# A change to a kernel

A Trainium2 kernel in Tile. Each change is traced through the code before it is run; then its result is given, and at the end why.

## The inputs

From the reference program:

~~~python
kernel_name = 'mk_hybrid_d1_jaxref_r8_c8e238'
~~~

The reference program's inputs, by name, type and shape:

~~~text
L0_attn_a_x: float32 [4, 512, 256]
L0_attn_a_W_Q: float32 [16, 256, 128]
L0_attn_a_W_K: float32 [16, 256, 128]
L0_attn_a_W_V: float32 [16, 256, 128]
L0_attn_a_W_O: float32 [16, 128, 256]
L0_attn_a_b_Q: float32 [16, 128]
L0_attn_a_b_K: float32 [16, 128]
L0_attn_a_b_V: float32 [16, 128]
L0_attn_a_b_O: float32 [256]
L0_attn_b_Wqa: float32 [256, 64]
L0_attn_b_Wqb: float32 [64, 3072]
L0_attn_b_Wkva: float32 [256, 128]
L0_attn_b_Wkvb: float32 [64, 4096]
L0_attn_b_Wout: float32 [2048, 256]
L0_ffn_conv_w: float32 [256, 2]
L0_ffn_Wq: float32 [256, 128]
L0_ffn_Wk: float32 [256, 128]
L0_ffn_Wv: float32 [256, 256]
L0_ffn_Wg: float32 [256, 256]
L0_ffn_router_w: float32 [16, 16, 2]
L0_ffn_Wout: float32 [256, 256]
~~~

## The kernel

This version passes the check below. Parts that the changes do not touch are left out, as marked.

~~~python
import math
from contextlib import ExitStack
import numpy as np
import concourse.bass as bass
import concourse.tile as tile
from concourse import mybir
from concourse._compat import with_exitstack
from concourse.masks import make_causal_mask, make_identity
F32 = mybir.dt.float32
AF = mybir.ActivationFunctionType
ALU = mybir.AluOpType
AX = mybir.AxisListType
PSUM = bass.MemoryType.PSUM
P = 128
B, S, D = 4, 512, 256
NT = S // P
DC = D // P
H = 16
DH = 128
RANK = 64
NOPE, ROPE, VDIM = 128, 64, 128
QHEAD = NOPE + ROPE
HDK, HDV = 8, 16
DK, DV = 128, 256
NIN = 2 * DK + 2 * DV + H
EPS = 1e-5
MASK = -1e30
@with_exitstack
def network(ctx: ExitStack, tc: tile.TileContext, ins: dict, out: bass.AP):
    nc = tc.nc
    const = ctx.enter_context(tc.tile_pool(name="const", bufs=1))
    xpool = ctx.enter_context(tc.tile_pool(name="x", bufs=1))
    xtpool = ctx.enter_context(tc.tile_pool(name="xT", bufs=6))
    lnpool = ctx.enter_context(tc.tile_pool(name="ln", bufs=2))
    psum = ctx.enter_context(tc.tile_pool(name="psum", bufs=1, space=PSUM))
    def ps_sc():
        return psum.tile([P, 512], F32, tag="sc", name="ps_sc", bufs=3)
    def ps_tp():
        return psum.tile([P, 512], F32, tag="tp", name="ps_tp", bufs=2)
    def ps_mm():
        return psum.tile([P, 512], F32, tag="mm", name="ps_mm", bufs=3)
    turn = [0]
    def evict(dst, src):
        turn[0] ^= 1
        if turn[0]:
            nc.vector.tensor_copy(dst, src)
        else:
            nc.scalar.copy(dst, src)
    x = [
        [xpool.tile([P, D], F32, tag=f"x{b}_{t}", name=f"x{b}_{t}") for t in range(NT)]
        for b in range(B)
    ]
    def load_x(b):
        for t in range(NT):
            nc.sync.dma_start(x[b][t], ins["x"][b, t * P : (t + 1) * P, :])
    load_x(0)
    ident = const.tile([P, P], F32, name="ident")
    make_identity(nc, ident)
    causal = const.tile([P, P], F32, name="causal")
    make_causal_mask(nc, causal, MASK)
    eps = const.tile([P, 1], F32, name="eps")
    nc.gpsimd.memset(eps, EPS)
    def layernorm_T(tiles, places):
        n = len(tiles)
        stats = lnpool.tile([P, n, 6], F32, name="stats")
        mv = lnpool.tile([P, n, 2], F32, name="mv")
        for i, xt in enumerate(tiles):
            nc.vector.bn_stats(stats[:, i, :], xt)
            nc.vector.bn_aggr(mv[:, i, :], stats[:, i, :])
        std = lnpool.tile([P, n], F32, name="std")
        nc.scalar.activation(std, mv[:, :, 1], AF.Sqrt, bias=eps, scale=1.0)
        rstd = lnpool.tile([P, n], F32, name="rstd")
        nc.vector.reciprocal(rstd, std)
        for i, (xt, place) in enumerate(zip(tiles, places)):
            xn = lnpool.tile([P, D], F32, name="xn")
            nc.vector.tensor_scalar(
                xn, xt, mv[:, i, 0:1], rstd[:, i : i + 1], ALU.subtract, ALU.mult
            )
            pt = ps_tp()
            for c in range(DC):
                nc.tensor.transpose(pt[:, c * P : (c + 1) * P], xn[:, c * P : (c + 1) * P], ident)
            evict(place, pt[:, : DC * P].rearrange("p (c s) -> p c s", c=DC))
    def new_xT():
        return xtpool.tile([P, DC, S], F32, tag="xT", name="xT")
    def xT_of_batch(b):
        xT = new_xT()
        layernorm_T(x[b], [xT[:, :, t * P : (t + 1) * P] for t in range(NT)])
        return xT
    Q = 32
    NQ = P // Q
    NB = NT * (NT + 1) // 2
    first_block = [k * NT - k * (k - 1) // 2 for k in range(NT)]
    def attend_scores(pool, mask, kT, qT, between):
        pr = pool.tile([P, NT, S], F32, tag="probs", name="probs", bufs=2)
        nmax = pool.tile([P, NT], F32, tag="nmax", name="nmax", bufs=4)
        total = pool.tile([P, NT], F32, tag="total", name="total", bufs=4)
        for t in range(NT):
            n = (t + 1) * P
            ps = ps_sc()
            nc.tensor.matmul(
                ps[:, :n], lhsT=qT[:, t * P : (t + 1) * P], rhs=kT[:, :n], start=True, stop=True
            )
            nc.vector.tensor_tensor_reduce(
                ps[:, :n], ps[:, :n], mask[:, S - n :], -1.0, 3.0e38, ALU.add, ALU.min, nmax[:, t : t + 1]
            )
            nc.scalar.activation(
                pr[:, t, :n],
                ps[:, :n],
                AF.Exp,
                bias=nmax[:, t : t + 1],
                scale=-1.0,
                accum_out=total[:, t : t + 1],
            )
            between(t)
        inv = pool.tile([P, NT], F32, tag="inv", name="inv", bufs=4)
        nc.vector.reciprocal(inv, total)
        for t in range(NT):
            n = (t + 1) * P
            nc.gpsimd.tensor_scalar(pr[:, t, :n], pr[:, t, :n], inv[:, t : t + 1], 1.0, ALU.mult, ALU.mult)
        return pr
    def turn_squares(pr, sq, k):
        f, n = first_block[k], NT - k
        nc.vector.transpose(
            sq[:, :, f : f + n, :].rearrange("p j t b -> p t j b"),
            pr[:, k:, k * P : (k + 1) * P].rearrange("p t (j b) -> p t j b", b=Q),
        )
    def carry_squares(pT, sq):
        for i in range(NQ):
            for j in range(NQ):
                nc.sync.dma_start(pT[j * Q : (j + 1) * Q, i], sq[i * Q : (i + 1) * Q, j])
    def attend_values(pT, values):
        pz = ps_mm()
        z = pz.rearrange("p (i t b) -> p i t b", i=NQ, t=NT)
        for k in range(NT):
            f, n = first_block[k], NT - k
            nc.tensor.matmul(
                z[:, :, k:, :],
                lhsT=values[k],
                rhs=pT[:, :, f : f + n, :],
                start=(k == 0),
                stop=(k == NT - 1),
            )
        return pz
    def attention_full():
        HG = 4
        with tc.tile_pool(name="aw", bufs=1) as wp, tc.tile_pool(name="a", bufs=2) as ap:
            wq = [wp.tile([P, DC, HG * DH], F32, name=f"wq{g}", tag=f"wq{g}") for g in range(H // HG)]
            wk = [wp.tile([P, DC, HG * DH], F32, name=f"wk{g}", tag=f"wk{g}") for g in range(H // HG)]
            wv = [wp.tile([P, DC, HG * DH], F32, name=f"wv{g}", tag=f"wv{g}") for g in range(H // HG)]
            bias = wp.tile([P, 3, H], F32, name="bias")
            bo = wp.tile([P, D], F32, name="bo")
            wo = wp.tile([P, H, D], F32, name="wo")
            nc.sync.dma_start(bias, ins["a_b"])
            for g in range(H // HG):
                for w, name in ((wq, "a_wq"), (wk, "a_wk"), (wv, "a_wv")):
                    nc.sync.dma_start(w[g], ins[name][:, :, g * HG * DH : (g + 1) * HG * DH])
                if g == 0:
                    nc.sync.dma_start(bo, ins["a_bo"].partition_broadcast(P))
                    for b in range(1, B):
                        load_x(b)
            nc.sync.dma_start(wo, ins["a_wo"])
            mask = wp.tile([P, S], F32, name="mask_a")
            nc.gpsimd.memset(mask[:, : S - P], 0.0)
            nc.vector.tensor_copy(mask[:, S - P :], causal)
            scale = 1.0 / math.sqrt(DH)
            bq = wp.tile([P, H], F32, name="bq")
            nc.vector.tensor_scalar(bq, bias[:, 0, :], scale, None, ALU.mult)
            xTs = {}
            def start(b):
                xTs[b] = xT_of_batch(b)
                for t in range(NT):
                    nc.gpsimd.tensor_tensor(x[b][t], x[b][t], bo, ALU.add)
            start(0)
            start(1)
            values = {}
            def project(b, h):
                xT = xTs[b]
                g, j = divmod(h, HG)
                if j == 0:
                    v = ap.tile([P, NT, HG * DH], F32, tag="v", name="v")
                    for t in range(NT):
                        pv = ps_mm()
                        for c in range(DC):
                            nc.tensor.matmul(
                                pv,
                                lhsT=xT[:, c, t * P : (t + 1) * P],
                                rhs=wv[g][:, c, :],
                                start=(c == 0),
                                stop=(c == DC - 1),
                            )
                        evict(v[:, t, :], pv)
                    values[b, g] = v
                qT = ap.tile([P, S], F32, tag="qT", name="qT", bufs=2)
                kT = ap.tile([P, S], F32, tag="kT", name="kT", bufs=2)
                for w, dst in ((wq, qT), (wk, kT)):
                    ps = ps_mm()
                    for c in range(DC):
                        nc.tensor.matmul(
                            ps,
                            lhsT=w[g][:, c, j * DH : (j + 1) * DH],
                            rhs=xT[:, c, :],
                            start=(c == 0),
                            stop=(c == DC - 1),
                        )
                    if dst is qT:
                        nc.scalar.activation(qT, ps, AF.Identity, bias=bq[:, h : h + 1], scale=scale)
                    else:
                        nc.vector.tensor_scalar(kT, ps, bias[:, 1, h : h + 1], None, ALU.add)
                return qT, kT
            heads = {}
            def finish(b, h, pT):
                g, j = divmod(h, HG)
                v = values[b, g]
                pz = attend_values(pT, [v[:, k, j * DH : (j + 1) * DH] for k in range(NT)])
                zT = ap.tile([P, NT, NQ, Q], F32, tag="zT", name="zT", bufs=10)
                nc.vector.tensor_scalar(
                    zT.rearrange("p t i b -> p i t b"),
                    pz.rearrange("p (i t b) -> p i t b", i=NQ, t=NT),
                    bias[:, 2, h : h + 1],
                    None,
                    ALU.add,
                )
                heads[h] = zT
                if h % HO == HO - 1:
                    for t in range(NT):
                        po = ps_mm()
                        for i in range(h + 1 - HO, h + 1):
                            nc.tensor.matmul(
                                po[:, :D],
                                lhsT=heads[i][:, t].rearrange("p i b -> p (i b)"),
                                rhs=wo[:, i, :],
                                start=(i % HO == 0),
                                stop=(i == h),
                            )
                        nc.vector.tensor_tensor(x[b][t], x[b][t], po[:, :D], ALU.add)
                if h == H - 1:
                    done.append(xT_of_batch(b))
            HO = 8
            done = []
            units = [(b, h) for b in range(B) for h in range(H)]
            n = len(units)
            projected = {0: project(*units[0])}
            probs, turned = {}, {}
            for i in range(n + 2):
                if i + 1 < n:
                    projected[i + 1] = project(*units[i + 1])
                sq = None
                if 0 < i <= n:
                    sq = ap.tile([P, NQ, NB, Q], F32, tag="squares", name="squares", bufs=2)
                    last = probs.pop(i - 1)
                def between(k):
                    if sq is not None:
                        turn_squares(last, sq, k)
                if i < n:
                    qT, kT = projected.pop(i)
                    probs[i] = attend_scores(ap, mask, kT, qT, between)
                else:
                    for k in range(NT):
                        between(k)
                if sq is not None:
                    turned[i - 1] = ap.tile([P, NQ, NB, Q], F32, tag="probsT", name="probsT", bufs=3)
                    carry_squares(turned[i - 1], sq)
                if i > 1:
                    finish(*units[i - 2], turned.pop(i - 2))
                if i < n and units[i][1] == H // 2 and units[i][0] + 2 < B:
                    start(units[i][0] + 2)
        return done
    fw = {}
    def gated_weights():
        w_in = const.tile([P, DC, NIN], F32, name="w_in")
        nc.sync.dma_start(w_in[:, :, : NIN - H], ins["f_in"])
        w_out = const.tile([P, DC, D], F32, name="w_out")
        nc.sync.dma_start(w_out, ins["f_out"])
        conv = const.tile([P, DC, 2], F32, name="conv")
        nc.sync.dma_start(conv, ins["f_conv"])
        rot = const.tile([P, 2, B - 1, HDK // 2], F32, name="rot")
        nc.sync.dma_start(rot, ins["c_rot"].partition_broadcast(P))
        with tc.tile_pool(name="fprep", bufs=1) as pp:
            wvT = pp.tile([P, DC, D], F32, name="wvT")
            nc.sync.dma_start(wvT, ins["f_wvT"])
            rw = pp.tile([P, DC, 2], F32, name="rw")
            nc.sync.dma_start(rw, ins["f_router"])
            diff = pp.tile([P, DC], F32, name="diff")
            nc.vector.tensor_tensor(diff, rw[:, :, 0], rw[:, :, 1], ALU.subtract)
            per_head = pp.tile([P, DC, H], F32, name="per_head")
            nc.gpsimd.memset(per_head, 1.0)
            nc.gpsimd.affine_select(
                per_head, per_head, [[P, DC], [-HDV, H]], ALU.is_ge, 0.0, base=0, channel_multiplier=1
            )
            nc.gpsimd.affine_select(
                per_head, per_head, [[-P, DC], [HDV, H]], ALU.is_ge, 0.0, base=HDV - 1, channel_multiplier=-1
            )
            for c in range(DC):
                nc.vector.tensor_scalar(
                    per_head[:, c, :], per_head[:, c, :], diff[:, c : c + 1], None, ALU.mult
                )
            for d in range(DC):
                ps = ps_mm()
                for c in range(DC):
                    nc.tensor.matmul(
                        ps[:, :H],
                        lhsT=wvT[:, c, d * P : (d + 1) * P],
                        rhs=per_head[:, c, :],
                        start=(c == 0),
                        stop=(c == DC - 1),
                    )
                nc.vector.tensor_copy(w_in[:, d, NIN - H :], ps[:, :H])
        fw.update(w_in=w_in, w_out=w_out, conv=conv, rot=rot)
    def gated(xTs, after):
        w_in, w_out, conv, rot = fw["w_in"], fw["w_out"], fw["conv"], fw["rot"]
        with tc.tile_pool(name="f", bufs=2) as fp, tc.tile_pool(name="cx", bufs=B) as cp:
            cxs = []
            for l in range(B):
                cx = cp.tile([P, DC, S], F32, tag="cx", name="cx")
                for c in range(DC):
                    nc.vector.tensor_scalar(cx[:, c, :], xTs[l][:, c, :], conv[:, c, 1:2], None, ALU.mult)
                    if l:
                        nc.vector.scalar_tensor_tensor(
                            cx[:, c, :], xTs[l - 1][:, c, :], conv[:, c, 0:1], cx[:, c, :], ALU.mult, ALU.add
                        )
                nc.scalar.activation(cx, cx, AF.Silu)
                cxs.append(cx)
            def project(t):
                qkv = fp.tile([P, B, 512], F32, tag="qkv", name="qkv")
                gate = fp.tile([P, B, DV], F32, tag="gate", name="gate")
                dl = fp.tile([P, B, H], F32, tag="dl", name="dl")
                for l in range(B):
                    pa, pb = ps_sc(), ps_mm()
                    for ps, lo, hi in ((pa, 0, 512), (pb, 512, NIN)):
                        for c in range(DC):
                            nc.tensor.matmul(
                                ps[:, : hi - lo],
                                lhsT=cxs[l][:, c, t * P : (t + 1) * P],
                                rhs=w_in[:, c, lo:hi],
                                start=(c == 0),
                                stop=(c == DC - 1),
                            )
                    nc.scalar.activation(qkv[:, l, :DK], pa[:, :DK], AF.Silu)
                    nc.scalar.copy(qkv[:, l, DK:], pa[:, DK:])
                    nc.scalar.activation(gate[:, l, :], pb[:, :DV], AF.Silu)
                    nc.vector.tensor_copy(dl[:, l, :], pb[:, DV : DV + H])
                return qkv, gate, dl
            def rotate(qkv):
                n = B - 1
# ... lines 345 to 350 left out
                tmp = [fp.tile(part, F32, tag=f"rot{i}", name=f"rot{i}", bufs=1) for i in range(4)]
                for dst, a, b in ((0, lo, cos), (1, hi, sin), (2, hi, cos), (3, lo, sin)):
                    nc.gpsimd.tensor_tensor(tmp[dst], a, b, ALU.mult)
                nc.gpsimd.tensor_tensor(lo, tmp[0], tmp[1], ALU.subtract)
                nc.gpsimd.tensor_tensor(hi, tmp[2], tmp[3], ALU.add)
            first = [0, 4, 7, 9]
            NP = 10
            def weigh(dl):
                r = fp.tile([P, B, H], F32, tag="r", name="r")
                nc.vector.tensor_scalar(r, dl, -(2.0**-25), None, ALU.is_ge)
                e = fp.tile([P, NP, H], F32, tag="e", name="e")
                for m in range(B):
                    n = B - m
                    nc.vector.tensor_tensor(
                        e[:, first[m] : first[m] + n, :],
                        r[:, m:, :],
                        r[:, m : m + 1, :].to_broadcast([P, n, H]),
                        ALU.is_equal,
                    )
                count = fp.tile([P, B, H], F32, tag="count", name="count")
                nc.vector.tensor_copy(count, e[:, 0:B, :])
                for m in range(1, B):
                    nc.vector.tensor_tensor(
                        count[:, m:, :], count[:, m:, :], e[:, first[m] : first[m] + B - m, :], ALU.add
                    )
                score = fp.tile([P, B, H], F32, tag="score", name="score")
                nc.vector.scalar_tensor_tensor(score, dl, -1.0, dl, ALU.mult, ALU.max)
                nc.scalar.activation(score, score, AF.Sigmoid)
                coef = fp.tile([P, B, H], F32, tag="coef", name="coef")
                nc.vector.reciprocal(coef, count)
                nc.vector.scalar_tensor_tensor(coef, coef, HDK**-0.5, score, ALU.mult, ALU.mult)
                for m in range(B):
                    pair = e[:, first[m] : first[m] + B - m, :]
                    nc.vector.tensor_tensor(pair, pair, coef[:, m:, :], ALU.mult)
                return e
            def mix(qkv, gate, e):
                prod = fp.tile([P, NP, DK], F32, tag="prod", name="prod", bufs=1)
                for m in range(B):
                    n = B - m
                    nc.vector.tensor_tensor(
                        prod[:, first[m] : first[m] + n, :],
                        qkv[:, m:, :DK],
                        qkv[:, m : m + 1, DK : 2 * DK].to_broadcast([P, n, DK]),
                        ALU.mult,
                    )
                a = fp.tile([P, NP, H], F32, tag="a", name="a")
                nc.vector.tensor_reduce(
                    a, prod.rearrange("p n (h d) -> p n h d", d=HDK), AX.X, ALU.add
                )
                nc.vector.tensor_tensor(a, a, e, ALU.mult)
                o = fp.tile([P, B, DV], F32, tag="o", name="o")
                for m in range(B):
                    n = B - m
                    dst = o if m == 0 else fp.tile([P, n, DV], F32, tag="part", name="part")
                    nc.vector.tensor_tensor(
                        dst.rearrange("p n (h d) -> p n h d", d=HDV),
                        qkv[:, m : m + 1, 2 * DK :]
                        .rearrange("p n (h d) -> p n h d", d=HDV)
                        .to_broadcast([P, n, H, HDV]),
                        a[:, first[m] : first[m] + n, :].unsqueeze(3).to_broadcast([P, n, H, HDV]),
                        ALU.mult,
                    )
                    if m:
                        nc.vector.tensor_tensor(o[:, m:, :], o[:, m:, :], dst, ALU.add)
                og = o.rearrange("p l (h d) -> p (l h) d", d=HDV)
                mean = fp.tile([P, B * H], F32, tag="mean", name="mean")
                nc.vector.tensor_reduce(mean, og, AX.X, ALU.add)
                nc.vector.tensor_scalar(mean, mean, 1.0 / HDV, None, ALU.mult)
                nc.vector.tensor_tensor(
                    og, og, mean.unsqueeze(2).to_broadcast([P, B * H, HDV]), ALU.subtract
                )
                sq = fp.tile([P, B * H, HDV], F32, tag="sq", name="sq", bufs=1)
                nc.scalar.activation(sq, og, AF.Square)
                var = fp.tile([P, B * H], F32, tag="var", name="var")
                nc.vector.tensor_reduce(var, sq, AX.X, ALU.add)
                nc.scalar.activation(var, var, AF.Sqrt, bias=eps, scale=1.0 / HDV)
                rstd = fp.tile([P, B * H], F32, tag="hrstd", name="hrstd")
                nc.vector.reciprocal(rstd, var)
                nc.vector.tensor_tensor(
                    og, og, rstd.unsqueeze(2).to_broadcast([P, B * H, HDV]), ALU.mult
                )
                nc.gpsimd.tensor_tensor(o, o, gate, ALU.mult)
                return o
            def finish(t, o):
                for l in range(B):
                    pt = ps_tp()
                    for c in range(DC):
                        nc.tensor.transpose(
                            pt[:, c * P : (c + 1) * P], o[:, l, c * P : (c + 1) * P], ident
                        )
                    oT = fp.tile([P, DC * P], F32, tag="oT", name="oT")
                    nc.scalar.copy(oT, pt[:, : DC * P])
                    po = ps_mm()
                    for c in range(DC):
                        nc.tensor.matmul(
                            po[:, :D],
                            lhsT=oT[:, c * P : (c + 1) * P],
                            rhs=w_out[:, c, :],
                            start=(c == 0),
                            stop=(c == DC - 1),
                        )
                    nc.vector.tensor_tensor(x[l][t], x[l][t], po[:, :D], ALU.add)
                after(t)
            projected = project(0)
            for t in range(NT):
                qkv, gate, dl = projected
                if t + 1 < NT:
                    projected = project(t + 1)
                rotate(qkv)
                o = mix(qkv, gate, weigh(dl))
                finish(t, o)
    lw = {}
    OCT = H // 8
    def lowrank_weights(wp):
        wqa = wp.tile([P, DC, 2, RANK], F32, name="wqa")
        wkv = wp.tile([P, DC, 3, 2, RANK], F32, name="wkv")
        cos = wp.tile([P, S], F32, name="cos")
        sin = wp.tile([P, S], F32, name="sin")
# ... lines 469 to 476 left out
        wq = wp.tile([P, OCT, 4, 2, RANK], F32, name="wqb")
        wqx = wp.tile([P, OCT, 4, 2, RANK], F32, name="wqx")
        pe = ins["b_wqpe"].rearrange("r i (o s p) d -> r i o s p d", s=2, p=4)
        for o in range(OCT):
            for s in range(2):
                nc.sync.dma_start(wq[RANK:, o, :, s, :], pe[:, 0, o, 1 - s])
                for i in range(2):
                    nc.sync.dma_start(wqx[i * RANK : (i + 1) * RANK, o, :, s, :], pe[:, 1, o, 1 - s])
        mask = wp.tile([P, S], F32, name="mask")
        nc.gpsimd.memset(mask[:, : S - 32], 0.0)
        for h in range(4):
            nc.vector.tensor_copy(mask[h * 32 : (h + 1) * 32, S - 32 :], causal[:32, :32])
        wvo = wp.tile([P, H // 2, D], F32, name="wvo")
        with tc.tile_pool(name="bprep", bufs=1) as pp:
            wqT = pp.tile([P, H, RANK], F32, name="wqT")
            nc.sync.dma_start(wqT, ins["b_wqT"])
            wkT = pp.tile([P, H, RANK], F32, name="wkT")
            nc.sync.dma_start(wkT, ins["b_wkT"])
            wvT = pp.tile([P, H, 2, RANK], F32, name="wvT2")
            for i in range(2):
                nc.sync.dma_start(wvT[:, :, i, :], ins["b_wvT"])
            wout = pp.tile([P, H, D], F32, name="wout")
            nc.sync.dma_start(wout, ins["b_wout"])
            for o in range(OCT):
                ps = ps_mm()
                for h in range(8):
                    nc.tensor.matmul(
                        ps[:RANK, h * RANK : (h + 1) * RANK],
                        lhsT=wqT[:, o * 8 + h, :],
                        rhs=wkT[:, o * 8 + h, :],
                        start=True,
                        stop=True,
                    )
                evict(
                    wq[:RANK, o],
                    ps[:RANK, :].rearrange("r (s p k) -> r p s k", s=2, p=4),
                )
            for h in range(H):
                ps = ps_mm()
                nc.tensor.matmul(
                    ps[:, :D],
                    lhsT=wvT[:, h].rearrange("p i r -> p (i r)"),
                    rhs=wout[:, h, :],
                    start=True,
                    stop=True,
                )
                quad, i, j = h // 4, (h % 4) // 2, h % 2
                half = slice(i * RANK, (i + 1) * RANK)
                evict(wvo[half, 2 * quad + j, :], ps[half, :D])
        lw.update(wqa=wqa, wkv=wkv, cos=cos, sin=sin, wq=wq, wqx=wqx, wvo=wvo, mask=mask)
    def attention_lowrank(xTs):
        wqa, wkv, cos, sin, wq, wqx, wvo, mask = (
            lw[k] for k in ("wqa", "wkv", "cos", "sin", "wq", "wqx", "wvo", "mask")
        )
        cos, sin = (w.rearrange("p (i q) -> p i q", q=32) for w in (cos, sin))
        scale = 1.0 / math.sqrt(QHEAD)
        lower, upper = slice(0, RANK), slice(RANK, P)
        done = []
        with tc.tile_pool(name="b", bufs=2) as bp, tc.tile_pool(name="bone", bufs=1) as op:
            probs = [op.tile([P, 4, (t + 1) * P], F32, name=f"probs{t}") for t in range(NT)]
            for t in range(NT):
                for i in range(3):
                    nc.gpsimd.memset(probs[t][:, i, t * P + (i + 1) * 32 :], 0.0)
            probsT = [
                op.tile([P, 2 * (i + 1), 2, S], F32, name=f"probsT{i}") for i in range(NT // 2)
            ]
            def rotated(first, second, ps):
                rank, straight, partner = (
                    p.rearrange("p (i q) -> p i q", q=32) for p in ps
                )
                nc.scalar.copy(first[lower], rank[lower])
                nc.scalar.copy(second[upper], rank[upper])
                t1 = bp.tile([P, S // 32, 32], F32, tag="turn1", name="turn1")
                nc.vector.tensor_tensor(t1, straight, cos, ALU.mult)
                t2 = bp.tile([P, S // 32, 32], F32, tag="turn2", name="turn2")
                nc.vector.tensor_tensor(t2, partner, sin, ALU.mult)
                nc.gpsimd.tensor_tensor(second[lower], t1[lower], t2[lower], ALU.add)
                nc.gpsimd.tensor_tensor(first[upper], t1[upper], t2[upper], ALU.add)
            batches = {}
            def compress(b):
                xT = xTs[b]
                qa = bp.tile([P, S], F32, tag="qa", name="qa")
                ps = ps_mm()
                for c in range(DC):
                    nc.tensor.matmul(
                        ps,
                        lhsT=wqa[:, c].rearrange("p i r -> p (i r)"),
                        rhs=xT[:, c, :],
                        start=(c == 0),
                        stop=(c == DC - 1),
                    )
                nc.scalar.activation(qa, ps, AF.Copy, scale=scale)
                pk = [ps_mm() for _ in range(3)]
                for i in range(3):
                    for c in range(DC):
                        nc.tensor.matmul(
                            pk[i],
                            lhsT=wkv[:, c, i].rearrange("p i r -> p (i r)"),
                            rhs=xT[:, c, :],
                            start=(c == 0),
                            stop=(c == DC - 1),
                        )
                keys = [bp.tile([P, S], F32, tag=f"kT{s}", name=f"kTb{s}") for s in range(2)]
                rotated(*(k.rearrange("p (i q) -> p i q", q=32) for k in keys), pk)
                val = bp.tile([P, NT, RANK], F32, tag="val", name="val")
                pc = ps_mm()
                for t in range(NT):
                    for c in range(DC):
                        nc.tensor.matmul(
                            pc[:, t * RANK : (t + 1) * RANK],
                            lhsT=xT[:, c, t * P : (t + 1) * P],
                            rhs=wkv[:, c, 0, 0, :],
                            start=(c == 0),
# ... lines 590 to 594 left out
            def project(b, o, p):
                if (b, o) not in queries:
                    queries[b, o] = [
                        bp.tile([P, S // 32, 4, 32], F32, tag=f"qT{s}", name=f"qTb{s}") for s in range(2)
                    ]
                qa = batches[b][0]
                pq = [ps_mm() for _ in range(3)]
                for ps, w, half in (
                    (pq[0], wq, lower),
                    (pq[1], wq, upper),
                    (pq[2], wqx, upper if p % 2 else lower),
                ):
                    nc.tensor.matmul(
                        ps,
                        lhsT=w[half, o, p].rearrange("r s k -> r (s k)"),
                        rhs=qa[half, :],
                        start=True,
                        stop=True,
                    )
                q = queries[b, o]
                rotated(q[0][:, :, p, :], q[1][:, :, p, :], pq)
            def scores(b, o, s, t):
# ... lines 617 to 619 left out
                nmax = bp.tile([P, 4], F32, tag="nmax", name="nmax", bufs=4)
                total = bp.tile([P, 4], F32, tag="total", name="total", bufs=4)
# ... lines 622 to 644 left out
                inv = bp.tile([P, 4], F32, tag="inv", name="inv", bufs=4)
# ... lines 646 to 653 left out
            def finish(b, o, s, t):
                pair, block = divmod(t, 2)
                pT = probsT[pair]
                for k in range(t + 1):
                    pt = ps_tp()
                    for i in range(4):
                        nc.tensor.transpose(
                            pt.rearrange("p (h i q) -> p h i q", h=4, i=4)[:, :, i, :],
                            probs[t][:, i, k * P : (k + 1) * P],
                            ident,
                        )
                    count[0] += 1
                    if count[0] % 3:
                        nc.scalar.copy(pT[:, k, block, :], pt)
                    else:
                        nc.vector.tensor_copy(pT[:, k, block, :], pt)
                if block == 0:
                    return
                val = batches[b][2]
                pz = ps_mm()
                for k in range(t + 1):
                    first = 0 if k < t else 1
                    for i in range(2):
                        nc.tensor.matmul(
                            pz[i * RANK : (i + 1) * RANK, first * 256 :],
                            lhsT=val[:, k, :],
                            rhs=pT[:, k, first:, i * 256 : (i + 1) * 256],
                            start=(k == 0),
                            stop=(k == t),
                        )
                quad = 2 * o + s
                if pair == 0:
                    quads[quad] = bp.tile([P, NT, 2 * P], F32, tag="zT", name="zTb", bufs=5)
                evict(quads[quad][:, t - 1 : t + 1, :].rearrange("p b n -> p (b n)"), pz)
                if quad < H // 4 - 1 or pair == 0:
                    return
                for tt in range(NT):
                    po = ps_mm()
                    for i in range(H // 2):
                        nc.tensor.matmul(
                            po[:, :D],
                            lhsT=quads[i // 2][:, tt, (i % 2) * P : (i % 2 + 1) * P],
                            rhs=wvo[:, i, :],
                            start=(i == 0),
                            stop=(i == H // 2 - 1),
                        )
                    nc.vector.tensor_tensor(x[b][tt], x[b][tt], po[:, :D], ALU.add)
                done.append(xT_of_batch(b))
            LAG = 2
# ... lines 703 to 722 left out
    with tc.tile_pool(name="bw", bufs=1) as bw:
        lowrank_weights(bw)
        lowrank_in = []
        def norm_next(t):
            if t == 0:
                lowrank_in.extend(new_xT() for _ in range(B))
            layernorm_T(
                [x[b][t] for b in range(B)],
                [lowrank_in[b][:, :, t * P : (t + 1) * P] for b in range(B)],
            )
        gated(gated_in, norm_next)
        gated_in = attention_lowrank(lowrank_in)
    def store(t):
        for b in range(B):
            nc.sync.dma_start(out[b, t * P : (t + 1) * P, :], x[b][t])
    gated(gated_in, store)
def _constants():
    f = np.float32
    j = np.arange(ROPE // 2, dtype=f)
    theta = f(10000.0) ** (f(-2.0) * j / f(ROPE))
    ang = (np.arange(S, dtype=f)[None, :] * theta[:, None].astype(f)).astype(f)
    c, s = np.cos(ang).astype(f), np.sin(ang).astype(f)
    cos = np.concatenate([np.ones((RANK, S), f), c, c])
    sin = np.concatenate([np.zeros((RANK, S), f), -s, s])
    inv = f(1.0) / f(10000.0) ** (np.arange(0, HDK, 2, dtype=f) / f(HDK))
    ang = (np.arange(1, B, dtype=f)[:, None] * inv[None, :].astype(f)).astype(f)
    rot = np.stack([np.cos(ang), np.sin(ang)]).astype(f)
    return {"c_cos": cos, "c_sin": sin, "c_rot": rot}
def _layout(inp):
    def rows(w):
        return w.reshape(-1, P, w.shape[-1]).transpose(1, 0, 2)
    def a(name):
        return np.asarray(inp[name])
    def heads(w):
        return w.transpose(1, 0, 2).reshape(D, H * DH)
    wqb = a("L0_attn_b_Wqb").reshape(RANK, H, QHEAD)
# ... lines 759 to 764 left out
    wv = a("L0_ffn_Wv")
# ... lines 766 to 788 left out
def kernel(**inputs):
# ... lines 790 to 794 left out
    for name, v in laid.items():
        arrays[f"in_{name}_dram"] = v
        ins[name] = nc.dram_tensor(
            f"in_{name}_dram", v.shape, mybir.dt.from_np(v.dtype), kind="ExternalInput"
        ).ap()
    out = nc.dram_tensor("out_0_dram", (B, S, D), F32, kind="ExternalOutput").ap()
# ... lines 801 to 805 left out
~~~

## The check

Each version is built for the chip and then run in the instruction-level simulator with its race detector on. The run must end, and the outputs must be finite and agree with the reference within bounds. A version can fail by a data race, a semaphore race, a deadlock, NaN or inf, wrong values, a read of memory that it has not written, or a refusal by the build. The simulator fills memory that was never written with NaN and refuses most reads of bytes that still belong to an earlier tile. Tile gives a tile its slot at its first write; tiles of one tag take their slots in the order in which the code first writes them, while other ready work may be reordered; a deadlock over slots is found when the kernel is built. The race detector takes semaphore waits and drains, with what follows from them, as order. Queue order serves between TensorE's matmuls and transposes, except in the row-tile case below; on another engine it does not order a compute instruction's write after an earlier compute instruction's read, whatever the distance. It also counts as data races, when nothing orders them, two engines on one PSUM bank and 32-partition quadrant, reads included; two matmuls from different row tiles of one tiling mode into one bank and quadrant; and two Pool instructions in which different Q7 cores both read or both write the same 16 partitions, the cores being counted from each operand's start partition. A wait on an engine's compute instruction covers its earlier compute instructions. Most reads of SBUF or PSUM bytes last written under another tensor's name are refused, padding included.

## Change 1, to the kernel above

~~~diff
--- before.py
+++ after.py
@@ -60,7 +60,7 @@
     make_causal_mask(nc, causal, MASK)
     eps = const.tile([P, 1], F32, name="eps")
     nc.gpsimd.memset(eps, EPS)
-    def layernorm_T(tiles, places):
+    def normalise(tiles):
         n = len(tiles)
         stats = lnpool.tile([P, n, 6], F32, name="stats")
         mv = lnpool.tile([P, n, 2], F32, name="mv")
@@ -71,53 +71,34 @@
         nc.scalar.activation(std, mv[:, :, 1], AF.Sqrt, bias=eps, scale=1.0)
         rstd = lnpool.tile([P, n], F32, name="rstd")
         nc.vector.reciprocal(rstd, std)
-        for i, (xt, place) in enumerate(zip(tiles, places)):
-            xn = lnpool.tile([P, D], F32, name="xn")
+        normed = []
+        for i, xt in enumerate(tiles):
+            xn = lnpool.tile([P, D], F32, name="xn", bufs=4)
             nc.vector.tensor_scalar(
                 xn, xt, mv[:, i, 0:1], rstd[:, i : i + 1], ALU.subtract, ALU.mult
             )
+            normed.append(xn)
+        return normed
+    def transpose_in(normed, places):
+        for xn, place in zip(normed, places):
             pt = ps_tp()
             for c in range(DC):
                 nc.tensor.transpose(pt[:, c * P : (c + 1) * P], xn[:, c * P : (c + 1) * P], ident)
             evict(place, pt[:, : DC * P].rearrange("p (c s) -> p c s", c=DC))
+    def layernorm_T(tiles, places):
+        transpose_in(normalise(tiles), places)
+    def tiles_of(xT):
+        return [xT[:, :, t * P : (t + 1) * P] for t in range(NT)]
     def new_xT():
         return xtpool.tile([P, DC, S], F32, tag="xT", name="xT")
     def xT_of_batch(b):
         xT = new_xT()
-        layernorm_T(x[b], [xT[:, :, t * P : (t + 1) * P] for t in range(NT)])
+        layernorm_T(x[b], tiles_of(xT))
         return xT
     Q = 32
     NQ = P // Q
     NB = NT * (NT + 1) // 2
     first_block = [k * NT - k * (k - 1) // 2 for k in range(NT)]
-    def attend_scores(pool, mask, kT, qT, between):
-        pr = pool.tile([P, NT, S], F32, tag="probs", name="probs", bufs=2)
-        nmax = pool.tile([P, NT], F32, tag="nmax", name="nmax", bufs=4)
-        total = pool.tile([P, NT], F32, tag="total", name="total", bufs=4)
-        for t in range(NT):
-            n = (t + 1) * P
-            ps = ps_sc()
-            nc.tensor.matmul(
-                ps[:, :n], lhsT=qT[:, t * P : (t + 1) * P], rhs=kT[:, :n], start=True, stop=True
-            )
-            nc.vector.tensor_tensor_reduce(
-                ps[:, :n], ps[:, :n], mask[:, S - n :], -1.0, 3.0e38, ALU.add, ALU.min, nmax[:, t : t + 1]
-            )
-            nc.scalar.activation(
-                pr[:, t, :n],
-                ps[:, :n],
-                AF.Exp,
-                bias=nmax[:, t : t + 1],
-                scale=-1.0,
-                accum_out=total[:, t : t + 1],
-            )
-            between(t)
-        inv = pool.tile([P, NT], F32, tag="inv", name="inv", bufs=4)
-        nc.vector.reciprocal(inv, total)
-        for t in range(NT):
-            n = (t + 1) * P
-            nc.gpsimd.tensor_scalar(pr[:, t, :n], pr[:, t, :n], inv[:, t : t + 1], 1.0, ALU.mult, ALU.mult)
-        return pr
     def turn_squares(pr, sq, k):
         f, n = first_block[k], NT - k
         nc.vector.transpose(
@@ -165,105 +146,163 @@
             scale = 1.0 / math.sqrt(DH)
             bq = wp.tile([P, H], F32, name="bq")
             nc.vector.tensor_scalar(bq, bias[:, 0, :], scale, None, ALU.mult)
-            xTs = {}
-            def start(b):
-                xTs[b] = xT_of_batch(b)
+            xTs, normed = {}, {}
+            def take_bias(b):
                 for t in range(NT):
                     nc.gpsimd.tensor_tensor(x[b][t], x[b][t], bo, ALU.add)
-            start(0)
-            start(1)
-            values = {}
-            def project(b, h):
-                xT = xTs[b]
+            for b in range(2):
+                xTs[b] = xT_of_batch(b)
+                take_bias(b)
+            values, queries, keys, probs, squares, turned, zTs = {}, {}, {}, {}, {}, {}, {}
+            def project_values(u, t):
+                b, h = units[u]
+                if t == 0:
+                    values[u] = ap.tile([P, NT, HG * DH], F32, tag="v", name="v")
+                pv = ps_mm()
+                for c in range(DC):
+                    nc.tensor.matmul(
+                        pv,
+                        lhsT=xTs[b][:, c, t * P : (t + 1) * P],
+                        rhs=wv[h // HG][:, c, :],
+                        start=(c == 0),
+                        stop=(c == DC - 1),
+                    )
+                nc.scalar.copy(values[u][:, t, :], pv)
+            def project(u, w):
+                b, h = units[u]
                 g, j = divmod(h, HG)
-                if j == 0:
-                    v = ap.tile([P, NT, HG * DH], F32, tag="v", name="v")
-                    for t in range(NT):
-                        pv = ps_mm()
-                        for c in range(DC):
-                            nc.tensor.matmul(
-                                pv,
-                                lhsT=xT[:, c, t * P : (t + 1) * P],
-                                rhs=wv[g][:, c, :],
-                                start=(c == 0),
-                                stop=(c == DC - 1),
-                            )
-                        evict(v[:, t, :], pv)
-                    values[b, g] = v
-                qT = ap.tile([P, S], F32, tag="qT", name="qT", bufs=2)
-                kT = ap.tile([P, S], F32, tag="kT", name="kT", bufs=2)
-                for w, dst in ((wq, qT), (wk, kT)):
-                    ps = ps_mm()
-                    for c in range(DC):
-                        nc.tensor.matmul(
-                            ps,
-                            lhsT=w[g][:, c, j * DH : (j + 1) * DH],
-                            rhs=xT[:, c, :],
-                            start=(c == 0),
-                            stop=(c == DC - 1),
-                        )
-                    if dst is qT:
-                        nc.scalar.activation(qT, ps, AF.Identity, bias=bq[:, h : h + 1], scale=scale)
-                    else:
-                        nc.vector.tensor_scalar(kT, ps, bias[:, 1, h : h + 1], None, ALU.add)
-                return qT, kT
-            heads = {}
-            def finish(b, h, pT):
-                g, j = divmod(h, HG)
-                v = values[b, g]
-                pz = attend_values(pT, [v[:, k, j * DH : (j + 1) * DH] for k in range(NT)])
-                zT = ap.tile([P, NT, NQ, Q], F32, tag="zT", name="zT", bufs=10)
+                ps = ps_mm()
+                for c in range(DC):
+                    nc.tensor.matmul(
+                        ps,
+                        lhsT=w[g][:, c, j * DH : (j + 1) * DH],
+                        rhs=xTs[b][:, c, :],
+                        start=(c == 0),
+                        stop=(c == DC - 1),
+                    )
+                if w is wq:
+                    queries[u] = ap.tile([P, S], F32, tag="qT", name="qT", bufs=2)
+                    nc.scalar.activation(
+                        queries[u], ps, AF.Identity, bias=bq[:, h : h + 1], scale=scale
+                    )
+                else:
+                    keys[u] = ap.tile([P, S], F32, tag="kT", name="kT", bufs=2)
+                    nc.vector.tensor_scalar(keys[u], ps, bias[:, 1, h : h + 1], None, ALU.add)
+            def score(u, t):
+                if t == 0:
+                    pr = ap.tile([P, NT, S], F32, tag="probs", name="probs", bufs=2)
+                    nmax = ap.tile([P, NT], F32, tag="nmax", name="nmax", bufs=4)
+                    total = ap.tile([P, NT], F32, tag="total", name="total", bufs=4)
+                    probs[u] = pr, nmax, total
+                pr, nmax, total = probs[u]
+                n = (t + 1) * P
+                ps = ps_sc()
+                nc.tensor.matmul(
+                    ps[:, :n],
+                    lhsT=queries[u][:, t * P : (t + 1) * P],
+                    rhs=keys[u][:, :n],
+                    start=True,
+                    stop=True,
+                )
+                nc.vector.tensor_tensor_reduce(
+                    ps[:, :n], ps[:, :n], mask[:, S - n :], -1.0, 3.0e38, ALU.add, ALU.min, nmax[:, t : t + 1]
+                )
+                nc.scalar.activation(
+                    pr[:, t, :n],
+                    ps[:, :n],
+                    AF.Exp,
+                    bias=nmax[:, t : t + 1],
+                    scale=-1.0,
+                    accum_out=total[:, t : t + 1],
+                )
+            def divide(u):
+                pr, _, total = probs[u]
+                inv = ap.tile([P, NT], F32, tag="inv", name="inv", bufs=4)
+                nc.vector.reciprocal(inv, total)
+                for t in range(NT):
+                    n = (t + 1) * P
+                    nc.gpsimd.tensor_scalar(
+                        pr[:, t, :n], pr[:, t, :n], inv[:, t : t + 1], 1.0, ALU.mult, ALU.mult
+                    )
+            def turn_one(u, k):
+                if k == 0:
+                    squares[u] = ap.tile([P, NQ, NB, Q], F32, tag="squares", name="squares", bufs=2)
+                turn_squares(probs[u][0], squares[u], k)
+            def carry(u):
+                turned[u] = ap.tile([P, NQ, NB, Q], F32, tag="probsT", name="probsT", bufs=3)
+                carry_squares(turned[u], squares.pop(u))
+            def mix(u):
+                b, h = units[u]
+                j = h % HG
+                v = values[u - j]
+                pz = attend_values(turned.pop(u), [v[:, k, j * DH : (j + 1) * DH] for k in range(NT)])
+                zTs[u] = ap.tile([P, NT, NQ, Q], F32, tag="zT", name="zT", bufs=9)
                 nc.vector.tensor_scalar(
-                    zT.rearrange("p t i b -> p i t b"),
+                    zTs[u].rearrange("p t i b -> p i t b"),
                     pz.rearrange("p (i t b) -> p i t b", i=NQ, t=NT),
                     bias[:, 2, h : h + 1],
                     None,
                     ALU.add,
                 )
-                heads[h] = zT
-                if h % HO == HO - 1:
-                    for t in range(NT):
-                        po = ps_mm()
-                        for i in range(h + 1 - HO, h + 1):
-                            nc.tensor.matmul(
-                                po[:, :D],
-                                lhsT=heads[i][:, t].rearrange("p i b -> p (i b)"),
-                                rhs=wo[:, i, :],
-                                start=(i % HO == 0),
-                                stop=(i == h),
-                            )
-                        nc.vector.tensor_tensor(x[b][t], x[b][t], po[:, :D], ALU.add)
-                if h == H - 1:
-                    done.append(xT_of_batch(b))
-            HO = 8
+            def output(u, t):
+                b, h = units[u]
+                po = ps_mm()
+                for i in range(HG):
+                    nc.tensor.matmul(
+                        po[:, :D],
+                        lhsT=zTs[u + i][:, t].rearrange("p i b -> p (i b)"),
+                        rhs=wo[:, h + i, :],
+                        start=(i == 0),
+                        stop=(i == HG - 1),
+                    )
+                nc.vector.tensor_tensor(x[b][t], x[b][t], po[:, :D], ALU.add)
             done = []
             units = [(b, h) for b in range(B) for h in range(H)]
             n = len(units)
-            projected = {0: project(*units[0])}
-            probs, turned = {}, {}
-            for i in range(n + 2):
-                if i + 1 < n:
-                    projected[i + 1] = project(*units[i + 1])
-                sq = None
-                if 0 < i <= n:
-                    sq = ap.tile([P, NQ, NB, Q], F32, tag="squares", name="squares", bufs=2)
-                    last = probs.pop(i - 1)
-                def between(k):
-                    if sq is not None:
-                        turn_squares(last, sq, k)
-                if i < n:
-                    qT, kT = projected.pop(i)
-                    probs[i] = attend_scores(ap, mask, kT, qT, between)
-                else:
-                    for k in range(NT):
-                        between(k)
-                if sq is not None:
-                    turned[i - 1] = ap.tile([P, NQ, NB, Q], F32, tag="probsT", name="probsT", bufs=3)
-                    carry_squares(turned[i - 1], sq)
-                if i > 1:
-                    finish(*units[i - 2], turned.pop(i - 2))
-                if i < n and units[i][1] == H // 2 and units[i][0] + 2 < B:
-                    start(units[i][0] + 2)
+            with tc.manual_schedule():
+                for t in range(NT):
+                    project_values(0, t)
+                project(0, wq)
+                project(0, wk)
+                for i in range(n + HG + 4):
+                    now = i < n
+                    if now:
+                        for t in range(3):
+                            score(i, t)
+                    if 0 < i <= n:
+                        for k in range(3):
+                            turn_one(i - 1, k)
+                    if i + 1 < n:
+                        project(i + 1, wq)
+                    if now:
+                        score(i, 3)
+                    if 0 < i <= n:
+                        turn_one(i - 1, 3)
+                        carry(i - 1)
+                    if i + 1 < n:
+                        project(i + 1, wk)
+                    if now:
+                        divide(i)
+                    if i // HG * HG + HG < n:
+                        project_values(i // HG * HG + HG, i % HG)
+                    if 1 < i < n + 2:
+                        mix(i - 2)
+                    first = (i - HG - 2) // HG * HG
+                    if 0 <= first < n:
+                        output(first, (i - HG - 2) % HG)
+                    b, h = divmod(i, H)
+                    if b + 2 < B and h in (8, 9):
+                        if h == 8:
+                            normed[b + 2] = normalise(x[b + 2])
+                            take_bias(b + 2)
+                        else:
+                            xTs[b + 2] = new_xT()
+                            transpose_in(normed[b + 2], tiles_of(xTs[b + 2]))
+                    if b and h == 6:
+                        normed[b - 1] = normalise(x[b - 1])
+                    if b and h == 7:
+                        done.append(new_xT())
+                        transpose_in(normed[b - 1], tiles_of(done[-1]))
         return done
     fw = {}
     def gated_weights():
~~~

### Trace

1. The diff, hunk by hunk.
 - `layernorm_T` is split into `normalise` and `transpose_in`. Tag `xn` goes from 2 to 4 slots of 1 KiB. `tp` PSUM tiles are allocated as before.
 - `tiles_of` is added. `attend_scores` is removed and its body moves into `score` and `divide` (tags `sc`, `probs`, `nmax`, `total`, `inv`).
 - `start` becomes `take_bias` plus separate norm and transpose steps.
 - `project_values(u, t)` fills one quarter of a `v` tile per call (tag `v`, PSUM `mm`). `project(u, w)` fills `qT` or `kT`.
 - `turn_one`, `carry` and `mix` handle `squares`, `probsT` and `zT`. `zT` goes from 10 to 9 slots.
 - `output(u, t)` sums 4 heads instead of 8.
 - The unit loop becomes `range(n + HG + 4)` with fixed places, inside `with tc.manual_schedule():`.

2. Loop ends. n = 64 and HG = 4, so i runs 0..71. `output` uses i-6: the last group, first = 60, runs at i = 66..69 with t = 0..3. `normalise(x[3])` needs b = 4 and h = 6, so i = 70, and the transposes run at i = 71. For batch 0 the last group is first = 12, at i = 18..21, and the norm is at i = 22. Every residual update precedes the norm that reads it. `done` receives batches 0, 1, 2, 3 at i = 23, 39, 55, 71.

3. Does each batch have its xT in time? `xTs[2]` is made at i = 9. Its first reader is `project_values(32, 0)` at i = 28. `xTs[3]` is made at i = 25 and first read at i = 44. `take_bias(2)` at i = 8 follows the statistics and the `xn` writes of the same tiles, so the norm sees x without `bo`, as it must. The read and the later write are on tracked tiles. This closes.

4. Tag `xn`: `normalise` makes 4 tiles before any transpose, with `bufs=4`. The pairs (8, 9), (22, 23), (24, 25), (38, 39) do not interleave. The calls elsewhere have 4 tiles each (NT = 4, B = 4). With 2 slots this order would stall; with 4 it does not.

5. Space. `xn` adds 2 KiB and `zT` drops 2 KiB, so the attention phase is level. The low-rank phase keeps the 2 KiB growth: `bw` about 26, `bone` 44, `b` about 74, x 16, xT 24, const about 9, ln about 4, near 198 KiB of about 208. Space is not the fault. PSUM stays 3 + 2 + 3 = 8 banks.

6. Tag `xT`, 6 slots: the order is xTs 0, 1, 2, done 0, xTs 3, done 1, done 2, done 3. The seventh (i = 55) can take the slot of `xTs[0]`, last read by the projections of batch 0. The eighth can take that of `xTs[1]`. This closes.

7. Tags `probs`, `qT`, `kT` with 2 slots. `score(i, 0)` takes the slot of unit i-2, whose squares were turned in trip i-1 (`turn_one(i - 1, 3)` there). `project(i + 1, wq)` takes the slot of `queries[i-1]`, whose last score was in trip i-1. The same holds for `kT`. `squares` for i-1 reuses that of i-3, already carried. `probsT` has 3 slots, with at most 2 live. All close in program order.

8. Tag `zT`, 9 slots. Group `first` is read until i = first+9. At that trip `mix` writes unit first+7, so 8 tiles are live. Unit first+9 is written at i = first+11, after the last `output` of the group. This closes too.

9. Tag `v`. The pool is `tc.tile_pool(name="a", bufs=2)`, and `ap.tile([P, NT, HG * DH], F32, tag="v", name="v")` gives no own bufs, so there are 2 slots. First writes: `values[0]` before the loop, `values[4]` at i = 0, and `values[8]` at i = 4, from `project_values(i // HG * HG + HG, i % HG)`. Has `values[0]` been finished at i = 4? Its readers are `mix(0..3)` through `v = values[u - j]`, and `mix(i - 2)` puts `mix(2)` at i = 4, after the `project_values` line, and `mix(3)` at i = 5. At the first write of `values[8]`, tiles `values[0]` and `values[4]` both still have readers ahead. Three tiles need two slots.

10. Compare the old order: `project(*units[i + 1])` made the third `v` at i = 7, while `finish` of unit 3 was at i = 5. There the slot was already free. The fault comes from starting the next group's values three trips earlier.

11. Can the later readers run first? If ready work could be moved freely, `pv(8, 0)` and `pv(8, 1)` would hold two of the three `mm` banks, and `mix(3)` could take the third and free the slot. But the loop is inside `tc.manual_schedule()`, whose name and use say that the written order is kept. In written order the ScalarE instruction `nc.scalar.copy(values[u][:, t, :], pv)` for u = 8, t = 0 waits for the release of `values[0]`.

12. Follow the wait. Under the kept order the Exp activations of trip 5 stand behind that copy. On TensorE, `score(5, 0..2)` takes the three `sc` banks, and `score(5, 3)` needs the bank that the Exp of `score(5, 0)` releases. That matmul is ahead of the `mix(3)` matmuls. So: copy waits for `mix(3)`, `mix(3)` stands behind `score(5, 3)`, `score(5, 3)` waits for Exp, and Exp stands behind the copy. The cycle is closed. A builder that gives slots in written order meets it even earlier, at the copy itself, since no release of `values[0]` has been issued.

13. Remaining values. `output` adds four-head sums twice as often, which changes only fp32 rounding. `values[u - j]` names the group's first unit, which is the key `project_values` writes. Every u key exists before use. `turn_one(i - 1, ...)` follows `divide(i - 1)` of the previous trip. The left-out lines (`rotate`, `compress`, `scores` and others) do not enter this.

14. Weighing. Indices, data flow, `zT`, `xn`, `xT` and space close. The third `v` tile at i = 4 against two slots does not, and under a kept order it blocks on every schedule, before any output. The only doubt is whether the manual schedule allows some reordering around the copy. The forecast is a deadlock over the slots of tag `v`, found most likely at the build.

Verdict before the run: it deadlocks (chance of passing: 9 in 100).

### Result

The version deadlocked.

~~~text
DeadlockException: Deadlock detected!
Tile v_564 (needed by I-568, InstTensorCopy from kernel.py::170) is waiting for a slot of tag 'v' (without tag= or offset=, a tile's tag is its name) of pool 'a' (bufs=2); all of that tag's slots are held by v_243, v_305.
Tile ps_sc_600 (needed by I-601, InstMatmult from kernel.py::200) is waiting for a slot of tag 'sc' of pool 'psum' (bufs=3); all of that tag's slots are held by ps_sc_579, ps_sc_583, ps_sc_587.
If the tiles on a line above must be live at the same time, raise bufs= for their tag or give some of them another tag.
  line 840, in kernel: with tile.TileContext(nc) as tc:
~~~

## Trying a fix

Step 9 found it: `v_564` is `values[8]`, and the holders `v_243` and `v_305` are `values[0]` and `values[4]`. The `ps_sc_600` line is step 12's tail, `score(5, 3)`. Starting two trips later puts that first write after `mix(3)`, without a third 8 KiB slot.

~~~diff
--- before.py
+++ after.py
@@ -284,6 +284,6 @@
                     if now:
                         divide(i)
-                    if i // HG * HG + HG < n:
-                        project_values(i // HG * HG + HG, i % HG)
+                    if 1 < i and (i - 2) // HG * HG + HG < n:
+                        project_values((i - 2) // HG * HG + HG, (i - 2) % HG)
                     if 1 < i < n + 2:
                         mix(i - 2)
~~~

`values[8]` is now first written at i = 6, after `mix(3)` at i = 5. A group starting at F is filled at i = F-2..F+1, before `mix(F)` at F+2; `1 < i` keeps negative offsets from rewriting group 0. The last group fills at 58..61. Slots and space stay as they were, and the other tags close in written order. The remaining risk is a fault that the deadlock hid, in left-out lines or under the manual schedule. Chance of passing: 86 in 100.

The patched version passed the check.

The run confirms the patch, which was not run on a chip. It cures the fault: from `values[8]` on, each `v` is now first written after the last reader of its slot. It gives up half of the four-trip lead: a group's last quarter is filled at F+1, one trip before `mix(F)`. Placing the call after `mix(i - 2)` and shifting by one trip would also order it.

## Why change 1 failed

The rule comes from the code and the message: in a kept written order, a new tile needs a slot whose last reader does not itself wait, through queue order or other slots, for the instruction that waits for the slot. Before the change two slots of tag `v` sufficed, because `project` made a group's whole `v` only one trip before the group's first scores, when `finish` had already read the group two back for the last time.

On a chip. The build stops while the instructions are being ordered, so no program exists and nothing reaches a chip.

The trace in hindsight. The forecast was right. Steps 9 and 12 decided it: step 9 found the tag and its holders, and step 12 traced the ring, whose two slot waits the message prints. Steps 11 and 12 took the kept order from the name `manual_schedule()`; the message supports it, since a free `mix(3)` could have released `values[0]`. The alternative in step 12, that the builder "meets it even earlier, at the copy itself", is not what is printed: the `sc` line belongs to trip 5, so other engines went on past the blocked copy. The doubt in step 14 about reordering around the copy is settled. Step 9's count alone does not make the deadlock: `mix(2)` also comes after the copy in written order, yet in a kept order TensorE had passed it when it stopped at `score(5, 3)`. The reader that could not run was `mix(3)`, which stands behind that matmul.

To carry over. When a change moves a tile's first write earlier in a pipelined loop under a manual schedule, count by trip the tiles of that tag whose last reader is still ahead, and compare with the tag's `bufs`, its own or its pool's. Where the tiles exceed the slots, follow for each slot whether the reader that would free it waits, through an engine's kept order or another tag's slots, for the new write; if it does for every slot, the version deadlocks.
